# A change to a kernel

A Trainium2 kernel in raw Bass. Each change is traced through the code before it is run; then its result is given, and at the end why.

## The inputs

From the reference program:

~~~python
kernel_name = 'mk_xattn_ffn_d1_seqx_r4_b6be1d'
~~~

The reference program's inputs, by name, type and shape:

~~~text
x: float32 [8, 512, 256]
ctx_1024: float32 [8, 64, 256]
L0_xattn_Wq: float32 [256, 16, 64]
L0_xattn_bq: float32 [16, 64]
L0_xattn_Wk: float32 [256, 16, 64]
L0_xattn_bk: float32 [16, 64]
L0_xattn_Wv: float32 [256, 16, 64]
L0_xattn_bv: float32 [16, 64]
L0_xattn_Wo: float32 [16, 64, 256]
L0_xattn_bo: float32 [256]
L0_ffn_wq: float32 [256, 256]
L0_ffn_wk: float32 [256, 256]
L0_ffn_wv: float32 [256, 256]
L0_ffn_wo: float32 [256, 256]
L0_ffn_w1: float32 [256, 1024]
L0_ffn_w2: float32 [1024, 256]
L0_ffn_w3: float32 [256, 1024]
L0_ffn_attn_norm_w: float32 [256]
L0_ffn_ff_norm_w: float32 [256]
L0_ffn_moe_norm_w: float32 [256]
L0_ffn_router_w: float32 [256, 8]
L0_ffn_ew1: float32 [8, 256, 256]
L0_ffn_ew2: float32 [8, 256, 256]
L0_ffn_ew3: float32 [8, 256, 256]
~~~

## The kernel

This version passes the check below. Parts that the changes do not touch are left out, as marked.

~~~python
from contextlib import ExitStack
import concourse.bass as bass
from concourse import mybir
ALU = mybir.AluOpType
ACT = mybir.ActivationFunctionType
AX = mybir.AxisListType
F32 = mybir.dt.float32
F32R = mybir.dt.float32r
BF16 = mybir.dt.bfloat16
P = 128
B, S, D = 8, 512, 256
T = S // P
KD = D // P
CH, CHD, CK = 16, 64, 64
PAIRS = CH // 2
H, HD = 16, 16
HB = P // HD
NREP = 6
KREP = NREP * HD
MROWS = 3
G = H // 4
FF = 1024
FB = FF // P
E, EH = 8, 256
EB = EH // P
EPS = 1e-5
REG = S * B + P
MT = 2 * S * B // P + E
EW = (2 * KD + EB) * D
MASKED = -1e30
Q_PART = (0, 0, 1, 1, 0, 2)
K_PART = (0, 1, 0, 1, 2, 0)
PER = dict(
# ... lines 34 to 45 left out
AHEAD = dict(fd_n=1, fd_ps=1, y=1, y_out=16)
def maxima(hp):
    return [("max", hp, t) for t in range(T)]
STEPS = [
# ... lines 50 to 71 left out
def steps_of(attention, net):
    if attention:
        return [s for s in STEPS if net or s[0][0] != "f"]
    order = [("f_out_t", G - 1), ("f_o_turn",), ("f_wo",), ("f_o_norm",), ("f_h_turn",), ("fu", 0)]
    for m in range(FB):
        order += ([("fu", m + 1)] if m + 1 < FB else []) + [("fd", m)]
    return order + [("f_end",), ("f_scale",)]
EARLY = 5 * T
SHIFTS = ((0, 8), (8, 12), (12, 16))
def up_banks(b, m):
    return (0, 1) if b is None and m % 2 else (4, 5)
def score_segments(j):
    order = (0, 1, 3, 2) if j % 2 == 0 else (2, 0, 1, 3)
    at = j * 1280
    found = []
    for kb in order:
        n = S - kb * P
        found.append((kb, at, n))
        at += n
    return found
def xattn_ffn(nc, A, out):
    per = PER
    counted = {}
    with ExitStack() as ctx:
        def sb(name, shape, dt=F32):
            return ctx.enter_context(nc.sbuf_tensor(name, shape, dt))
        def sem(name):
            return ctx.enter_context(nc.semaphore(name))
# ... lines 100 to 107 left out
        fin = {n: sem("fin_" + n) for n in ("pair_free", "gates", "mix", "sum", "sq", "eps", "ri", "scaled", "y", "y_free")}
        got = [sem(f"got{i}") for i in range(2)]
        y_in = [sem(f"y_in{i}") for i in range(2)]
# ... lines 111 to 126 left out
        mw_bc = sb("mw_bc", [P, D])
# ... lines 128 to 151 left out
        def part(a, n):
            return room[:, a:a + n]
# ... lines 154 to 195 left out
        scaled = gT[:, :, :].rearrange("p i n -> p (i n)").rearrange("p (t d) -> p t d", t=T)
# ... lines 197 to 222 left out
        gate_all = sb("gate_all", [P, B * T * 2])
# ... lines 224 to 230 left out
        ri = sb("ri", [P, 2, T])
# ... lines 232 to 238 left out
        pair = room[:, 0:2 * T * 2 * D].rearrange("p (i t k d) -> p i t k d", i=2, t=T, k=2)
        mixed = room[:, 4096:4096 + 2 * T * D].rearrange("p (i t d) -> p i t d", i=2, t=T)
        y_sb = room[:, 6144:6144 + 2 * T * D].rearrange("p (i t d) -> p i t d", i=2, t=T)
        squares_e = room[:, 8192:8192 + 2 * T * D].rearrange("p (i t d) -> p i t d", i=2, t=T)
        gate_now = sb("gate_now", [P, 2, T * 2])
        ss_e = sb("ss_e", [P, 2, T])
        se_e = sb("se_e", [P, 2, T])
        ri_e = sb("ri_e", [P, 2, T])
        ps = ctx.enter_context(nc.psum_tensor("ps", [P, 8 * 512], F32))
        def bank(i, n=512, at=0):
            return ps[:, i * 512 + at:i * 512 + at + n]
        def internal(name, shape, dt=F32):
            return nc.dram_tensor(name, shape, dt, kind="Internal").ap()
# ... lines 252 to 258 left out
        def done(ins, name, n=1):
            counted[name] = counted.get(name, 0) + n
            return ins.then_inc(sems[name], n)
        def need(eng, b, name, k):
            eng.wait_ge(sems[name], b * per[name] + k + AHEAD.get(name, 0))
        def before(eng, b, name):
            if not (isinstance(b, int) and b == 0):
                eng.wait_ge(sems[name], b * per[name] + AHEAD.get(name, 0))
        def carry_wait():
            nc.vector.memset(spare[:, :], 0.0)
        def in_batches(eng, walk, before_last=lambda: None):
            walk(0, None)
            with eng.Fori(1, B, 1) as b:
                walk(b, b - 1)
            before_last()
            walk(None, B - 1)
        def walked(b, c):
            return steps_of(b is not None, c is not None)
        def in_tiles(eng, walk, peeled=1):
            for q in range(peeled):
                walk(q, q == 0, False)
            with eng.Fori(peeled, MT // 4 - 1, 1) as q:
                walk(q, False, False)
            walk(MT // 4 - 1, False, True)
        x_v = A["x"].rearrange("b (t p) d -> b p t d", p=P)
        o_v = out.rearrange("b (t p) d -> b p t d", p=P)
        def at_batch(v, b):
            return v[b:b + 1, :, :, :].rearrange("a p t d -> p (a t) d") if isinstance(b, int) else v[bass.ds(b, 1), :, :, :].rearrange("a p t d -> p (a t) d")
        def span(b, n):
            return slice(b * n, (b + 1) * n) if isinstance(b, int) else bass.ds(b * n, n)
        block = ctx.enter_context(nc.Block())
        @block.sync
        def _(sp):
            def load_x(b):
                before(sp, b, "xb")
                before(sp, b, "xn1")
                done(sp.dma_start(xin[:, :, :], at_batch(x_v, b)), "x_in", 16)
# ... lines 296 to 310 left out
            def load_late_weights():
                for dst, src in ((wq, "L0_ffn_wq"), (wk, "L0_ffn_wk")):
                    sp.dma_start(dst[:, :, :], A[src].rearrange("(k p) n -> p k n", p=P)).then_inc(p0["w_late"], 16)
                sp.dma_start(wv[:, :, 0:D], A["L0_ffn_wv"].rearrange("(k p) n -> p k n", p=P)).then_inc(p0["w_late"], 16)
                sp.dma_start(wv[:, :, D:D + E], A["L0_ffn_router_w"].rearrange("(k p) n -> p k n", p=P)).then_inc(p0["w_late"], 16)
                for dst, src in ((wo, "L0_ffn_wo"), (w13_in[0], "L0_ffn_w1"), (w13_in[1], "L0_ffn_w3"), (w2, "L0_ffn_w2")):
                    sp.dma_start(dst[:, :, :], A[src].rearrange("(k p) n -> p k n", p=P)).then_inc(p0["w_late"], 16)
                for dst, src in ((aw_bc, "L0_ffn_attn_norm_w"), (fw_bc, "L0_ffn_ff_norm_w"), (mw_bc, "L0_ffn_moe_norm_w")):
                    sp.dma_start(dst[:, :], A[src].partition_broadcast(P)).then_inc(p0["w_late"], 16)
            def batch(b, c):
# ... lines 321 to 352 left out
                if c is not None:
                    need(sp, c, "y", 1)
                    done(sp.dma_start(at_batch(y_d, c), yb[:, :, :]), "y_out", 16)
            def tiles(q, is_first, is_last):
                for i in range(4):
                    row = sp.value_load(table[0:1, 1, span(q * 4 + i, 1)], min_val=0, max_val=E * REG)
                    if not is_first:
                        sp.wait_ge(moe["xT_ps"], q * 4 + i - 3)
                        sp.sem_inc(moe["xs_free"], 1)
                    sp.dma_start(xs[:, i, :], xs_d[bass.ds(row, P), :]).then_inc(xs_in[i], 16)
# ... lines 363 to 388 left out
            def load_pair(n, i):
                sp.dma_start(pair[:, i, :, :, :].rearrange("p t k d -> p t (k d)"), at_batch(pairs_v, n)).then_inc(got[i], 16)
            for i in range(2):
                load_pair(i, i)
            for i in range(2):
                sp.dma_start(y_sb[:, i, :, :], at_batch(y_d, i)).then_inc(y_in[i], 16)
            with sp.Fori(0, B // 2 - 1, 1) as q:
                for i in range(2):
                    sp.wait_ge(fin["mix"], q * 2 + i + 1)
                    sp.sem_inc(fin["pair_free"], 1)
                    load_pair(q * 2 + i + 2, i)
                for i in range(2):
                    sp.wait_ge(fin["y"], q * 2 + i + 1)
                    sp.sem_inc(fin["y_free"], 1)
                    sp.dma_start(at_batch(o_v, q * 2 + i), y_sb[:, i, :, :]).then_inc(o_out[i], 16)
                for i in range(2):
                    sp.wait_ge(o_out[i], q * 16 + 16)
                    sp.sem_inc(fin["y_free"], 1)
                    sp.dma_start(y_sb[:, i, :, :], at_batch(y_d, q * 2 + i + 2)).then_inc(y_in[i], 16)
            for i in range(2):
                sp.wait_ge(fin["y"], B - 1 + i)
                sp.dma_start(at_batch(o_v, B - 2 + i), y_sb[:, i, :, :]).then_inc(o_out[i], 16)
            for i in range(2):
                sp.wait_ge(o_out[i], 16 * (B // 2))
        @block.gpsimd
        def _(pool):
# ... lines 415 to 452 left out
            def carry_wait():
                g.tensor_tensor(spare_p[:, :], neg_half[:, 0:1], neg_half[:, 0:1], ALU.mult)
            def batch(b, c):
                steps = {"pool_a": 0, "pool_f": 0}
                def rsqrt(n, dst, src, over, name, count, ve):
                    k, w = steps[count], src.shape[-1]
                    steps[count] += 1
                    done(g.tensor_tensor(ve[:, k, 0:w], src, eps[:, over, 0:w], ALU.add), count)
                    need(pool, n, count, k + 1)
                    done(g.tensor_tensor(dst, ve[:, k, 0:w], neg_half[:, 0:w], ALU.pow), name)
                def crossed(t):
                    need(pool, b, "mv2", t + 1)
                    rsqrt(b, rs2[:, t:t + 1], mv2[:, t, 1:2], 0, "rstd2", "pool_a", ve_a)
                for step in walked(b, c):
# ... lines 467 to 469 left out
                    elif step[0] == "f_wo":
                        for i in range(2):
                            need(pool, c, "wo_sq", i + 1)
                        rsqrt(c, ri[:, 0, :], ss[:, 0, :], 1, "wo_ri", "pool_f", ve_f)
                    elif step[0] == "f_o_norm":
                        need(pool, c, "wo_n", 2)
# ... lines 476 to 480 left out
                    elif step[0] == "x_bias":
# ... lines 482 to 484 left out
                        done(g.tensor_tensor(x1[:, :, :], xin[:, :, :], bo_bc[:, :].unsqueeze(1).to_broadcast([P, T, D]), ALU.add), "xb")
                    elif step[0] == "sum":
                        t = step[1]
                        need(pool, b, "sc_rec", t + 1)
                        v = s_sb[:, t % 2, :].rearrange("p (h k) -> p h k", h=CH)
                        done(g.tensor_tensor(v, v, crec[:, t % 2, :].unsqueeze(2).to_broadcast([P, CH, CK]), ALU.mult), "sc_nrm")
                    elif step[0] == "cv":
                        crossed(step[1])
# ... lines 493 to 505 left out
                    elif step[0] == "f_end":
                        need(pool, c, "fd_sq", 1)
                        rsqrt(c, ri[:, 1, :], ss[:, 1, :], 1, "fd_ri", "pool_f", ve_f)
                        need(pool, c, "fd_n", 1)
                        need(pool, c, "yb", 1)
                        done(g.tensor_tensor(yb[:, :, :], yb[:, :, :], scaled, ALU.add), "y")
            in_batches(pool, batch)
            def tiles(q, is_first, is_last):
                for i in range(4):
                    t = q * 4 + i
                    g.tensor_copy(ids_off[:, i:i + 1], spare_off[:, span(t, 1)]).then_inc(moe["ids_off"], 1)
                    pool.wait_ge(moe["ids_off"], t + 1)
                    pool.wait_ge(ids_in[i], q * 16 + 16)
                    g.tensor_tensor(ids_u[:, i:i + 1], ids_in_sb[:, i:i + 1], ids_off[:, i:i + 1], ALU.add).then_inc(moe["ids"], 1)
                    pool.wait_ge(moe["ids"], t + 1)
                    pool.wait_ge(moe["eo"], t + 1)
                    carry_wait()
                    g.indirect_dma_start(pair_d, bass.IndirectOffsetOnAxis(ids_u[:, i:i + 1], 0), eo[:, i, :], None).then_inc(eo_out[i], 16)
            pool.wait_ge(moe["table"], 3)
            in_tiles(pool, tiles)
            for i in range(4):
                pool.wait_ge(eo_out[i], 16 * (MT // 4))
            with pool.Fori(0, B // 2, 1) as q:
                for i in range(2):
                    n = q * 2 + i
                    pool.wait_ge(fin["sq"], n + 1)
                    g.tensor_tensor(se_e[:, i, :], ss_e[:, i, :], eps[:, 1, :], ALU.add).then_inc(fin["eps"], 1)
                    pool.wait_ge(fin["eps"], n + 1)
                    g.tensor_tensor(ri_e[:, i, :], se_e[:, i, :], neg_half[:, :], ALU.pow).then_inc(fin["ri"], 1)
        @block.tensor
        def _(pe):
# ... lines 537 to 561 left out
            def v_at(kb, h):
                return (kb * H + h) * (HD + 1)
            def batch(b, c):
                def turn(n, src, banks, waits, name):
                    for t2 in range(2):
                        for w, count in waits(t2):
                            need(pe, n, w, count)
                        for k in range(KD):
                            for t in (2 * t2, 2 * t2 + 1):
                                last = tr(bank(banks[t2], P, (k * 2 + t % 2) * P), src[:, t, k * P:(k + 1) * P], ident[:, :])
                        done(last, name)
                def out_t(n, grp):
                    need(pe, n, "av_sb", grp + 1)
                    if grp:
                        need(pe, n, "o_nrm", grp)
                    if grp < 2:
                        need(pe, n, "mT_sb", grp + 2)
                    for t in range(T):
                        last = tr(bank(5, P, t * P), av[:, t * P:(t + 1) * P], ident[:, :])
                    done(last, "avT_ps")
                for step in walked(b, c):
# ... lines 583 to 587 left out
                    elif kind == "m_build":
                        need(pe, b, "kv_in", 64)
                        for i in range(4):
# ... lines 591 to 593 left out
                            for a in range(4):
                                pa = half * 4 + a
                                last = mm(bank(i, P, a * P), wqT[:, pa, k * P:(k + 1) * P], k_bd[:, pa, :], start=True, stop=True)
                            done(last, "m_ps")
                    elif kind == "bqk":
                        need(pe, b, "bq", 1)
                        for i in range(2):
                            need(pe, b, ("m_act", "m_dve")[i], 1)
                            for a in range(4):
                                pa = i * 4 + a
                                last = mm(bank(i, P, a * P), bq_bc[:, pa, :], k_bd[:, pa, :], start=True, stop=True)
                            done(last, "bqk_ps")
                    elif kind == "vw":
                        for i in range(4):
# ... lines 608 to 611 left out
                            for a in range(2):
                                last = mm(bank(2 + i % 2, D, a * D), v_bd[:, 2 * i + a, :], wo_c[:, 2 * i + a, :], start=True, stop=True)
                            done(last, "vw_ps")
                    elif kind == "cs":
# ... lines 616 to 660 left out
                    elif kind == "slots":
                        need(pe, b, "mask", 1)
                        need(pe, b, "v_sb", T)
                        mb = maskb[:, :, :].rearrange("p t e -> p (t e)")
                        mm(bank(0, T * E), before_b[:, :], mb, start=True, stop=True)
                        done(mm(bank(0, T * E, T * E), ones_b[:, :], mb, start=True, stop=True), "rank_ps")
                    elif kind == "max":
                        hp, t = step[1:]
# ... lines 669 to 678 left out
                        for i in range(2):
# ... lines 680 to 682 left out
                            else:
                                o = 6 + i
                                need(pe, b, "a_max", 2 * nmax - EARLY + i - (1 if nmax > EARLY else i))
                                if nmax == EARLY and c is not None:
                                    need(pe, c, "fd_n", 1)
                            mm(bank(o, n), q_rep[0:KREP, h, t * P:n], k_rep[0:KREP, h, 0:n], start=True, stop=False)
                            last = mm(bank(o, P, t * P), ident_b[:, :], mask_qk[:, :], start=False, stop=True)
                            if i or nmax >= EARLY:
                                done(last, "a_ps")
# ... lines 692 to 702 left out
                    elif kind == "score":
# ... lines 704 to 713 left out
                        for j in range(4):
                            for kb, at, w in score_segments(j):
# ... lines 716 to 718 left out
                                mm(ps[:, o:o + w], k_rep[0:KREP + MROWS, 4 * grp + j, kb * P:(kb + 1) * P],
                                   q_rep[0:KREP + MROWS, 4 * grp + j, kb * P:S], start=True, stop=False, skip_group_check=True)
                                last = mm(ps[:, o:o + P], ident_b[:, :], mask_kq[:, :], start=False, stop=True, skip_group_check=True)
                        done(last, "b_ps")
                    elif kind == "value":
# ... lines 724 to 729 left out
                        for kb in range(T):
                            for j in range(4):
                                at = [a for k, a, _ in score_segments(j) if k == kb][0]
                                w = S - kb * P
                                last = mm(ps[32 * j:32 * j + 32, 4 * 512 + kb * P:5 * 512], v_aug[:, v_at(kb, 4 * grp + j):v_at(kb, 4 * grp + j) + 32],
                                          prob[:, grp % 2, at:at + w], start=(kb == 0), stop=(kb == T - 1),
                                          skip_group_check=True, tile_position=(0, 32 * j))
                        done(last, "av_ps")
                    elif kind == "out_t":
# ... lines 739 to 765 left out
                    elif kind == "fd":
                        m = step[1]
                        need(pe, c, "fu_g", m + 1)
                        for t in range(T):
                            last = mm(bank((6, 7)[t // 2], D, t % 2 * D), gT[:, m % 2, t * P:(t + 1) * P], w2[:, m, :],
                                      start=(m == 0 and t % 2 == 0), stop=(m == FB - 1), skip_group_check=True)
                        done(last, "fd_ps")
            in_batches(pe, batch)
            pe.wait_ge(sems["b_exp"], B * per["b_exp"])
            pe.wait_ge(moe["table"], 2)
            pe.wait_ge(moe["ew_in"], 16 * 3 * E)
            def tiles(q, is_first, is_last):
                def turn_x(t, i):
                    pe.wait_ge(xs_in[i % 4], (q + i // 4) * 16 + 16)
                    if not (is_first and i < 2):
                        pe.wait_ge(moe["xT"], t - 1)
                    for k in range(KD):
                        last = tr(bank(i % 2, P, k * P), xs[:, i % 4, k * P:(k + 1) * P], ident[:, :])
                    last.then_inc(moe["xT_ps"], 1)
                def up(t, i):
                    at = pe.value_load(table[0:1, 0, span(t, 1)], min_val=0, max_val=(E - 1) * EW)
                    pe.wait_ge(moe["xT"], t + 1)
                    if not (is_first and i < 2):
                        pe.wait_ge(moe["g"], t - 1)
                    for k in range(KD):
                        last = mm(bank(2 + i % 2), xsT[:, i % 2, k * P:(k + 1) * P], ew[:, bass.ds(at + k * 2 * D, 2 * D)], start=(k == 0), stop=(k == KD - 1))
                    last.then_inc(moe["up_ps"], 1)
                def turn_g(t, i):
                    pe.wait_ge(moe["g"], t + 1)
                    if not (is_first and i < 2):
                        pe.wait_ge(moe["gT"], t - 1)
                    for k in range(EB):
                        last = tr(bank(4 + i % 2, P, k * P), e_g[:, i % 2, k * P:(k + 1) * P], ident[:, :])
                    last.then_inc(moe["gT_ps"], 1)
                def down(t, i):
                    at = pe.value_load(table[0:1, 0, span(t, 1)], min_val=0, max_val=(E - 1) * EW)
                    pe.wait_ge(moe["gT"], t + 1)
                    if not (is_first and i < 2):
                        pe.wait_ge(moe["eo"], t - 1)
                    for m in range(EB):
                        last = mm(bank(6 + i % 2, D), e_gT[:, i % 2, m * P:(m + 1) * P], ew[:, bass.ds(at + KD * 2 * D + m * D, D)], start=(m == 0), stop=(m == EB - 1))
                    last.then_inc(moe["dn_ps"], 1)
                if is_first:
                    turn_x(0, 0)
                for i in range(4):
                    t = q * 4 + i
                    up(t, i)
                    if is_first and i == 2:
                        pe.wait_ge(sems["fd_n"], B + AHEAD["fd_n"])
                    if not (is_first and i == 0):
                        turn_g(t - 1, (i - 1) % 4 + (0 if i else 8))
                    if not (is_last and i == 3):
                        turn_x(t + 1, i + 1)
                    if not (is_first and i < 2):
                        down(t - 2, (i - 2) % 4 + (0 if i > 1 else 8))
                if is_last:
# ... lines 822 to 826 left out
        def _(act):
            fn = nc.scalar.activation
            for i in range(6):
                act.wait_ge(p0["tr_ps"], i + 1)
                src = bank(i)
                if i < 2:
                    fn(ctxT[:, i, :], src, ACT.Copy).then_inc(p0["tr_sb"], 1)
                else:
                    k, a0 = (i - 2) // 2, (i - 2) % 2 * 4
                    fn(wqT[:, a0:a0 + 4, k * P:(k + 1) * P], src.rearrange("p (a n) -> p a n", a=4), ACT.Copy).then_inc(p0["tr_sb"], 1)
            for i in range(2 * PAIRS):
                act.wait_ge(p0["kv_ps"], i + 1)
# ... lines 839 to 842 left out
                if i % 2 == 0:
                    fn(kv_st[:, i % 4, :], bank(6 + i % 2), ACT.Identity, bias=bk[:, i // 2:i // 2 + 1], scale=CHD ** -0.5).then_inc(p0["kv_sb"], 1)
                else:
                    fn(kv_st[:, i % 4, :], bank(6 + i % 2), ACT.Identity, bias=bv[:, i // 2:i // 2 + 1]).then_inc(p0["kv_sb"], 1)
            act.wait_ge(p0["kv_sb"], 16)
            def batch(b, c):
                def spread(n, dst, banks, src_name, name):
                    for t2 in range(2):
                        need(act, n, src_name, t2 + 1)
                        done(fn(dst[:, :, t2 * 2 * P:(t2 + 1) * 2 * P], bank(banks[t2]).rearrange("p (k n) -> p k n", k=KD), ACT.Copy), name)
                for step in walked(b, c):
                    kind = step[0]
                    if kind == "x_turn":
                        spread(b, xnT, (2, 3), "xT1", "xnT")
                    elif kind == "m_build":
# ... lines 858 to 860 left out
                        for i in (0, 2):
                            need(act, b, "m_ps", i + 1)
                            done(fn(m_sb[:, i // 2, 0:512], bank(i), ACT.Copy), "m_act")
                    elif kind == "bqk":
                        for i in range(2):
                            need(act, b, "bqk_ps", i + 1)
                            done(fn(bqk[:, i * 512:(i + 1) * 512], bank(i), ACT.Copy), "bqk_sb")
                    elif kind == "vw":
                        for i in range(4):
                            need(act, b, "vw_ps", i + 1)
                            done(fn(vw[:, 2 * i:2 * i + 2, :], bank(2 + i % 2).rearrange("p (a n) -> p a n", a=2), ACT.Copy), "vw_sb")
                    elif kind == "exp":
                        t = step[1]
                        need(act, b, "sc_sub", t + 1)
                        done(fn(s_sb[:, t % 2, :], s_sb[:, t % 2, :], ACT.Exp), "sc_exp")
                    elif kind == "ct":
                        t = step[1]
                        for half in range(2):
                            need(act, b, "pT_ps", 2 * t + half + 1)
                            if t >= 2:
                                need(act, b, "pv_ps", t - 1)
                            done(fn(pT[:, t % 2, half * 512:(half + 1) * 512], bank(2 + half), ACT.Copy), "pT_sb")
                    elif kind == "x2_turn":
                        spread(b, xn2T, (2, 3), "xT2", "xn2T")
                    elif kind == "qk":
                        before(act, b, "k_out")
                        for a in range(4):
                            need(act, b, "qk_ps", a + 1)
                            done(fn(parts[0][:, a, :], bank(a), ACT.Copy, scale=(HD ** -0.5 if a < 2 else 1.0)), "part1")
                            if a >= 1:
                                need(act, b, "rest1", a)
                                done(fn(parts[1][:, a - 1, :], rest[:, (a - 1) % 2, :], ACT.Copy), "part2")
                        if c is None:
                            act.wait_ge(p0["w_late"], 16 * 11)
                            for w, src in zip((w1, w3), w13_in):
                                fn(w[:, 0, :, :], src, ACT.Copy).then_inc(p0["split_hi"], 1)
                        need(act, b, "rest1", 4)
                        done(fn(parts[1][:, 3, :], rest[:, 1, :], ACT.Copy), "part2")
                    elif kind == "v":
                        for t in range(T):
                            need(act, b, "lg", t + 1)
                            done(fn(v_heads[:, t, :, 0:HD], bank(t, D).rearrange("p (h d) -> p h d", h=H), ACT.Copy), "v_sb")
                    elif kind == "route":
                        need(act, b, "gmax", 1)
                        done(fn(g_b, g_a, ACT.Exp), "gexp")
                    elif kind == "score":
                        grp, u = step[1:]
                        n = grp * 5 + u
                        need(act, b, "b_ps", n + 1)
                        if u == 0 and grp >= 2:
                            need(act, b, "av_ps", grp - 1)
                        done(fn(prob[:, grp % 2, u * 1024:(u + 1) * 1024], ps[:, n % 2 * 1024:n % 2 * 1024 + 1024], ACT.Exp), "b_exp")
                    elif kind == "value":
                        grp = step[1]
                        need(act, b, "av_ps", grp + 1)
                        if grp:
                            need(act, b, "avT_ps", grp)
                        done(fn(av[:, :], bank(4), ACT.Copy), "av_sb")
                    elif kind == "f_o_turn":
                        spread(c, oT, (6, 7), "oT_ps", "oT_sb")
                    elif kind == "f_wo":
                        for i in range(2):
                            need(act, c, "wo_ps", i + 1)
                            for t in (2 * i, 2 * i + 1):
                                last = fn(squares[:, t, :], bank((6, 7)[i], D, t % 2 * D), ACT.Square, accum_out=ss[:, 0, t:t + 1])
                            done(last, "wo_sq")
                    elif kind == "f_h_turn":
                        spread(c, hT[:, 0, :, :], (6, 7), "hT_ps", "hT_sb")
                    elif kind == "fu":
                        m = step[1]
                        need(act, c, "fu_ps", m + 1)
                        if m >= 2:
                            need(act, c, "fu_g", m - 1)
                        done(fn(th[:, m % 2, :], bank(up_banks(b, m)[0]), ACT.Tanh, scale=0.5), "fu_th")
                    elif kind == "f_end":
                        need(act, c, "fd_ps", FB)
                        need(act, c, "fu_g", FB)
                        for t in range(T):
                            last = fn(squares[:, t, :], bank((6, 7)[t // 2], D, t % 2 * D), ACT.Square, accum_out=ss[:, 1, t:t + 1])
                        done(last, "fd_sq")
            in_batches(act, batch)
            def tiles(q, is_first, is_last):
                def x_out(t, i):
                    act.wait_ge(moe["xT_ps"], t + 1)
                    if not (is_first and i < 2):
                        act.wait_ge(moe["up_ps"], t - 1)
                    fn(xsT[:, i % 2, :], bank(i % 2, D), ACT.Copy).then_inc(moe["xT"], 1)
                def eo_copy(t, i, sent):
                    if sent is not None:
                        act.wait_ge(eo_out[i], sent * 16)
                    row = act.value_load(table[0:1, 1, span(t, 1)], min_val=0, max_val=E * REG)
                    act.dma_start(ids_in_sb[:, i:i + 1], ids_d[bass.ds(row, P), :]).then_inc(ids_in[i], 16)
                    act.wait_ge(moe["dn_ps"], t + 1)
                    fn(eo[:, i, :], bank(6 + i % 2, D), ACT.Copy).then_inc(moe["eo"], 1)
                if is_first:
                    x_out(0, 0)
                for i in range(4):
                    t = q * 4 + i
                    act.wait_ge(moe["up_ps"], t + 1)
                    if not (is_first and i < 2):
                        act.wait_ge(moe["u"], t - 1)
                    fn(e_th[:, i % 2, :], bank(2 + i % 2, D), ACT.Tanh, scale=0.5).then_inc(moe["th"], 1)
                    if not (is_last and i == 3):
                        x_out(t + 1, i + 1)
                    if i >= 2:
                        eo_copy(t - 2, i - 2, None if is_first else q)
                    elif not is_first:
                        eo_copy(t - 2, i + 2, None if isinstance(q, int) and q == 1 else q - 1)
                if is_last:
                    eo_copy(t - 1, 2, q)
                    eo_copy(t, 3, q)
            act.wait_ge(moe["zero"], 16 * 2 * (E + 1))
            act.wait_ge(sems["scat"], B * per["scat"])
            in_tiles(act, tiles, 2)
            def square(n, i):
                act.wait_ge(fin["mix"], n + 1)
                for t in range(T):
                    last = fn(squares_e[:, i, t, :], mixed[:, i, t, :], ACT.Square, accum_out=ss_e[:, i, t:t + 1])
                last.then_inc(fin["sq"], 1)
            with act.Fori(0, B // 2, 1) as q:
                for i in range(2):
                    square(q * 2 + i, i)
        @block.vector
        def _(dve):
            v = nc.vector
            dve.wait_ge(p0["bias_ps"], 1)
            for i, (dst, scale) in enumerate(((bq, 1.0), (bk, CHD ** -0.5), (bv, 1.0))):
                v.tensor_scalar(dst[:, :], bank(7, PAIRS, i * PAIRS), scale, None, ALU.mult).then_inc(p0["bk"], 1)
            dve.wait_ge(p0["bk"], 3)
            dve.wait_ge(p0["const"], 9)
            dve.wait_ge(p0["iota"], 9)
            at = 0
            for dst, n, scale in ((e_less, E, 1.0), (e_row, E, REG / 4), (tile_at, S * B // P, 1.0), (tile_no, MT, 1.0),
                                  (pad_ids, E + 1, 1.0), (ids_all, 2 * B * T, 1.0)):
                v.tensor_scalar(dst[:, :], iotas[:, at:at + n], scale, None, ALU.mult).then_inc(p0["const"], 1)
                at += n
            dve.wait_ge(p0["const"], 15)
            n_link = [0]
            def chain(ins):
                n_link[0] += 1
                ins.then_inc(moe["table_step"], 1)
                dve.wait_ge(moe["table_step"], n_link[0])
            def make_table():
                dve.wait_ge(sems["slot"], B)
                counts = ahead[:, 0, :]
                v.tensor_tensor(n_tiles[:, :], counts, e_row[:, :], ALU.add).then_inc(moe["table_step"], 1)
                n_link[0] += 1
                dve.wait_ge(moe["table_step"], n_link[0])
                v.tensor_copy(zero_row[:, :], n_tiles[:, :]).then_inc(moe["table"], 1)
                dve.wait_ge(moe["table"], 1)
                chain(v.tensor_tensor(cmp_j[:, :, :], counts.unsqueeze(2).to_broadcast([P, E, S * B // P]),
                                      tile_at[:, :].unsqueeze(1).to_broadcast([P, E, S * B // P]), ALU.is_gt))
                chain(v.tensor_reduce(n_tiles[:, :], cmp_j[:, :, :], AX.X, ALU.add))
                chain(v.memset(first[:, 0:1], 0.0))
                for e in range(E):
                    chain(v.tensor_tensor(first[:, e + 1:e + 2], first[:, e:e + 1], n_tiles[:, e:e + 1], ALU.add))
                total = first[:, E:E + 1]
                tile_c, expert, start, row = (t_a[:, i, :] for i in range(4))
                chain(v.tensor_scalar(start, tile_no[:, :], 1.0, total, ALU.add, ALU.min))
                chain(v.tensor_scalar(tile_c, start, -1.0, None, ALU.add))
                by_expert = [P, MT, E]
                starts = first[:, 0:E].unsqueeze(1).to_broadcast(by_expert)
                chain(v.tensor_tensor(begun[:, :, :], tile_c.unsqueeze(2).to_broadcast(by_expert), starts, ALU.is_ge))
                chain(v.tensor_reduce(expert, begun[:, :, :], AX.X, ALU.add))
                chain(v.tensor_tensor(begun[:, :, :], begun[:, :, :], starts, ALU.mult))
                chain(v.tensor_reduce(start, begun[:, :, :], AX.X, ALU.max))
                chain(v.tensor_scalar(expert, expert, -1.0, None, ALU.add))
                chain(v.tensor_tensor(row, tile_c, start, ALU.subtract))
                chain(v.tensor_scalar(row, row, float(P), None, ALU.mult))
                chain(v.scalar_tensor_tensor(row, expert, float(REG), row, ALU.mult, ALU.add))
                chain(v.tensor_scalar(table[:, 0, :], expert, float(EW), None, ALU.mult))
                chain(v.tensor_scalar(start, tile_no[:, :], total, None, ALU.is_lt))
                chain(v.tensor_scalar(row, row, -float(E * REG), None, ALU.add))
                chain(v.tensor_tensor(row, row, start, ALU.mult))
                v.tensor_scalar(table[:, 1, :], row, float(E * REG), None, ALU.add).then_inc(moe["table"], 1)
                chain(v.tensor_scalar(start, tile_no[:, :], total, None, ALU.is_ge))
                chain(v.tensor_tensor(start, start, tile_no[:, :], ALU.mult))
                v.tensor_scalar(spare_off[:, :], start, float(P), None, ALU.mult).then_inc(moe["table"], 1)
            def batch(b, c):
                links = [0]
                def link(ins):
                    links[0] += 1
                    done(ins, "dve_step")
                    need(dve, b, "dve_step", links[0])
                def per_tile(x):
                    return x.unsqueeze(2).to_broadcast([P, T, E])
                def per_expert(x):
                    return x.unsqueeze(1).to_broadcast([P, T, E])
                def out_t(n, grp):
                    need(dve, n, "avT_ps", grp + 1)
                    t4 = bank(5).rearrange("p (t j c) -> p t j c", t=T, j=4)
                    done(v.reciprocal(orec[:, :, :], t4[:, :, :, HD]), "o_rec")
                    need(dve, n, "o_rec", grp + 1)
                    done(v.tensor_tensor(o_tok[:, :, grp * 64:(grp + 1) * 64].rearrange("p t (j d) -> p t j d", j=4), t4[:, :, :, 0:HD],
                                         orec[:, :, :].unsqueeze(3).to_broadcast([P, T, 4, HD]), ALU.mult), "o_nrm")
                def normed(t):
                    need(dve, b, "rstd2", t + 1)
                    if t == 0 and c is not None:
                        need(dve, c, "hT_ps", 2)
                        need(dve, c, "yb", 1)
                    done(v.tensor_scalar(xn[:, t, :], x1[:, t, :], mv2[:, t, 0:1], rs2[:, t:t + 1], ALU.subtract, ALU.mult), "xn2")
                for step in walked(b, c):
                    kind = step[0]
                    if kind == "x_norm":
# ... lines 1065 to 1076 left out
                        for t in range(T):
                            last = v.tensor_scalar(xh[:, t, :], xin[:, t, :], mv1[:, t, 0:1], rs1[:, t:t + 1], ALU.subtract, ALU.mult)
                        done(last, "xn1")
                    elif kind == "x_turn":
# ... lines 1081 to 1090 left out
                    elif kind == "cs":
# ... lines 1092 to 1102 left out
                        done(v.tensor_tensor(s3, s3, cmax[:, t % 2, :].unsqueeze(2).to_broadcast([P, CH, CK]), ALU.subtract), "sc_sub")
                    elif kind == "sum":
                        t = step[1]
                        need(dve, b, "sc_exp", t + 1)
# ... lines 1107 to 1126 left out
                    elif kind == "qk":
                        if c is None:
                            dve.wait_ge(p0["w_late"], 16 * 11)
                            for w in (aw_bc, fw_bc, mw_bc):
                                v.tensor_scalar(w[:, :], w[:, :], float(D) ** 0.5, None, ALU.mult).then_inc(p0["norms"], 1)
                            dve.wait_ge(p0["norms"], 3)
                        for a in range(4):
                            need(dve, b, "part1", a + 1)
                            if a >= 2:
                                need(dve, b, "part3", a - 1)
                            done(v.scalar_tensor_tensor(rest[:, a % 2, :], bank(a), (HD ** -0.5 if a < 2 else 1.0), parts[0][:, a, :], ALU.mult, ALU.subtract), "rest1")
                    elif kind == "v":
                        for t in range(T):
# ... lines 1140 to 1145 left out
                    elif kind == "route":
# ... lines 1147 to 1151 left out
                        link(v.reciprocal(g1[:, 2, :], g1[:, 1, :]))
                        link(v.tensor_tensor(g_a, g_b, per_tile(g1[:, 2, :]), ALU.mult))
                        for k, (probs, one) in enumerate(((g_a, mask1), (g_b, mask2))):
                            link(v.tensor_reduce(gate_b[:, :, k], probs, AX.X, ALU.max))
                            link(v.tensor_tensor(g_c, probs, per_tile(gate_b[:, :, k]), ALU.is_equal))
                            link(v.tensor_tensor(g_c, g_c, per_expert(e_less[:, :]), ALU.mult))
                            link(v.tensor_reduce(g1[:, 3 + k, :], g_c, AX.X, ALU.min))
                            link(v.tensor_tensor(one, per_expert(e_less[:, :]), per_tile(g1[:, 3 + k, :]), ALU.is_equal))
                            if k == 0:
                                link(v.scalar_tensor_tensor(g_b, mask1, -2.0, g_a, ALU.mult, ALU.add))
                        done(v.tensor_tensor(maskb[:, :, :], mask1, mask2, ALU.add), "mask")
                        done(v.tensor_copy(gate_all[:, span(b, 2 * T)], gate_b[:, :, :].rearrange("p t k -> p (t k)")), "slot_copy")
                    elif kind == "slots":
                        need(dve, b, "rank_ps", 1)
                        count = bank(0, T * E, T * E).rearrange("p (t e) -> p t e", t=T)
                        for t in range(T):
                            link(v.tensor_tensor(ahead[:, t + 1, :], ahead[:, t, :], count[:, t, :], ALU.add))
                        link(v.tensor_tensor(pos, ahead[:, 0:T, :], bank(0, T * E).rearrange("p (t e) -> p t e", t=T), ALU.add))
                        link(v.tensor_tensor(pos, pos, per_expert(e_row[:, :]), ALU.add))
                        for k, one in enumerate((mask1, mask2)):
                            link(v.tensor_tensor(g_c, pos, one, ALU.mult))
                            link(v.tensor_reduce(idx_f[:, :, k], g_c, AX.X, ALU.add))
                        before(dve, b, "scat")
                        link(v.tensor_copy(idx_u[:, :], idx_f[:, :, :].rearrange("p t k -> p (t k)")))
                        link(v.tensor_copy(ahead[:, 0, :], ahead[:, T, :]))
                        done(v.tensor_copy(ids_now[:, :], ids_all[:, span(b, 2 * T)]), "slot")
                    elif kind == "max":
                        hp, t = step[1:]
                        nmax = hp * T + t
                        if nmax < EARLY:
                            need(dve, b, "a_ps", nmax + 1)
                            o = nmax % 2 * 1024
                            pair_ps = ps[:, o:o + 1024].rearrange("p (i n) -> p i n", i=2)[:, :, 0:(t + 1) * P]
                            done(v.tensor_reduce(nm[:, t, 2 * hp:2 * hp + 2], pair_ps, AX.X, ALU.max, negate=True), "a_max")
                        else:
                            for i in range(2):
                                need(dve, b, "a_ps", 2 * nmax - EARLY + i + 1)
                                done(v.tensor_reduce(nm[:, t, 2 * hp + i:2 * hp + i + 1], bank(6 + i, (t + 1) * P), AX.X, ALU.max, negate=True), "a_max")
                    elif kind == "shift_parts":
                        i = step[1]
# ... lines 1192 to 1213 left out
                    elif kind == "f_o_norm":
                        need(dve, c, "wo_ri", 1)
                        need(dve, c, "oT_ps", 2)
                        for i in range(2):
                            for t in (2 * i, 2 * i + 1):
                                last = v.scalar_tensor_tensor(o_tok[:, t, :], bank((6, 7)[i], D, t % 2 * D), ri[:, 0, t:t + 1], aw_bc[:, :], ALU.mult, ALU.mult)
                            done(last, "wo_n")
                    elif kind == "fu":
                        m = step[1]
                        need(dve, c, "fu_th", m + 1)
                        if m == 0:
                            before(dve, c, "y")
                            if b is not None:
                                need(dve, b, "xT1", 2)
                        done(v.scalar_tensor_tensor(th[:, m % 2, :], th[:, m % 2, :], 1.0, bank(up_banks(b, m)[0]), ALU.add, ALU.mult), "fu_u")
                        need(dve, c, "fu_u", m + 1)
                        if m >= 2:
                            need(dve, c, "fd_ps", m - 1)
                        else:
                            before(dve, c, "fd_ps")
                        done(v.scalar_tensor_tensor(gT[:, m % 2, :], th[:, m % 2, :], 0.5, bank(up_banks(b, m)[1]), ALU.mult, ALU.mult), "fu_g")
                    elif kind == "f_scale":
                        need(dve, c, "fd_ri", 1)
                        for t in range(T):
                            last = v.scalar_tensor_tensor(scaled[:, t, :], bank((6, 7)[t // 2], D, t % 2 * D), ri[:, 1, t:t + 1], fw_bc[:, :], ALU.mult, ALU.mult)
                        done(last, "fd_n")
            in_batches(dve, batch, make_table)
            def tiles(q, is_first, is_last):
                def g_out(t, i):
                    dve.wait_ge(moe["gT_ps"], t + 1)
                    if not (is_first and i < 2):
                        dve.wait_ge(moe["dn_ps"], t - 1)
                    v.tensor_copy(e_gT[:, i % 2, :], bank(4 + i % 2, D)).then_inc(moe["gT"], 1)
                for i in range(4):
                    t = q * 4 + i
                    if not (is_first and i == 0):
                        g_out(t - 1, (i - 1) % 4 + (0 if i else 8))
                    dve.wait_ge(moe["th"], t + 1)
                    v.scalar_tensor_tensor(e_uu[:, i % 2, :], e_th[:, i % 2, :], 1.0, bank(2 + i % 2, D), ALU.add, ALU.mult).then_inc(moe["u"], 1)
                    dve.wait_ge(moe["u"], t + 1)
                    if not (is_first and i < 2):
                        dve.wait_ge(moe["gT_ps"], t - 1)
                    v.scalar_tensor_tensor(e_g[:, i % 2, :], e_uu[:, i % 2, :], 0.5, bank(2 + i % 2, D, D), ALU.mult, ALU.mult).then_inc(moe["g"], 1)
                if is_last:
                    g_out(t, 3)
            in_tiles(dve, tiles)
            dve.wait_ge(moe["dn_ps"], MT)
            with dve.Fori(0, B // 2, 1) as q:
                for i in range(2):
                    n = q * 2 + i
                    v.tensor_copy(gate_now[:, i, :], gate_all[:, span(n, 2 * T)]).then_inc(fin["gates"], 1)
                    dve.wait_ge(fin["gates"], n + 1)
                    dve.wait_ge(got[i], q * 16 + 16)
                    for t in range(T):
                        last = v.tensor_scalar(mixed[:, i, t, :], pair[:, i, t, 0, :], gate_now[:, i, 2 * t:2 * t + 1], None, ALU.mult)
                    last.then_inc(fin["sum"], 1)
                    dve.wait_ge(fin["sum"], n + 1)
                    for t in range(T):
                        last = v.scalar_tensor_tensor(mixed[:, i, t, :], pair[:, i, t, 1, :], gate_now[:, i, 2 * t + 1:2 * t + 2], mixed[:, i, t, :], ALU.mult, ALU.add)
                    last.then_inc(fin["mix"], 1)
                for i in range(2):
                    n = q * 2 + i
                    dve.wait_ge(fin["ri"], n + 1)
                    for t in range(T):
                        last = v.scalar_tensor_tensor(mixed[:, i, t, :], mixed[:, i, t, :], ri_e[:, i, t:t + 1], mw_bc[:, :], ALU.mult, ALU.mult)
                    last.then_inc(fin["scaled"], 1)
                    dve.wait_ge(fin["scaled"], n + 1)
                    dve.wait_ge(y_in[i], q * 16 + 16)
                    v.tensor_tensor(y_sb[:, i, :, :], y_sb[:, i, :, :], mixed[:, i, :, :], ALU.add).then_inc(fin["y"], 1)
        assert counted == {n: 2 * x for n, x in per.items()}, [(n, counted.get(n), 2 * per[n]) for n in per if counted.get(n) != 2 * per[n]]
_INS = ['x', 'ctx_1024', 'L0_xattn_Wq', 'L0_xattn_bq', 'L0_xattn_Wk', 'L0_xattn_bk', 'L0_xattn_Wv', 'L0_xattn_bv',
        'L0_xattn_Wo', 'L0_xattn_bo', 'L0_ffn_wq', 'L0_ffn_wk', 'L0_ffn_wv', 'L0_ffn_wo', 'L0_ffn_w1', 'L0_ffn_w2',
        'L0_ffn_w3', 'L0_ffn_attn_norm_w', 'L0_ffn_ff_norm_w', 'L0_ffn_moe_norm_w', 'L0_ffn_router_w', 'L0_ffn_ew1',
        'L0_ffn_ew2', 'L0_ffn_ew3']
def kernel(**inputs):
    import numpy as np
    import concourse.bacc as bacc
    from concourse.bass_utils import run_bass_kernel_spmd
    nc = bacc.Bacc("TRN2", target_bir_lowering=False, num_devices=1, dynamic_dma_scratch_size=8192)
    arrays, args = {}, {}
    for name in _INS:
        a = np.ascontiguousarray(inputs[name])
        arrays[f"in_{name}"] = a
        args[name] = nc.dram_tensor(f"in_{name}", a.shape, mybir.dt.from_np(a.dtype), kind="ExternalInput").ap()
    out = nc.dram_tensor("out_x", (B, S, D), F32, kind="ExternalOutput").ap()
    xattn_ffn(nc, args, out)
    r = run_bass_kernel_spmd(nc, [arrays], core_ids=[0])
    return r.results[0]["out_x"]
~~~

## The check

Each version is built for the chip and then run in the instruction-level simulator with its race detector on. The run must end, and the outputs must be finite and agree with the reference within bounds. A version can fail by a data race, a semaphore race, a deadlock, NaN or inf, wrong values, a read of memory that it has not written, or a refusal by the build. The simulator fills memory that was never written with NaN and refuses most reads of bytes that still belong to an earlier tile.

## Change 1, to the kernel above

~~~diff
--- before.py
+++ after.py
@@ -972,14 +972,25 @@
             act.wait_ge(moe["zero"], 16 * 2 * (E + 1))
             act.wait_ge(sems["scat"], B * per["scat"])
             in_tiles(act, tiles, 2)
+            def first_result(n, i, count):
+                act.wait_ge(fin["gates"], n + 1)
+                act.wait_ge(got[i], count * 16)
+                for t in range(T):
+                    last = fn(pair[:, i, t, 0, :], pair[:, i, t, 0, :], ACT.Copy, scale=gate_now[:, i, 2 * t:2 * t + 1])
+                last.then_inc(fin["sum"], 1)
             def square(n, i):
                 act.wait_ge(fin["mix"], n + 1)
                 for t in range(T):
                     last = fn(squares_e[:, i, t, :], mixed[:, i, t, :], ACT.Square, accum_out=ss_e[:, i, t:t + 1])
                 last.then_inc(fin["sq"], 1)
-            with act.Fori(0, B // 2, 1) as q:
+            first_result(0, 0, 1)
+            first_result(1, 1, 1)
+            with act.Fori(1, B // 2, 1) as q:
                 for i in range(2):
-                    square(q * 2 + i, i)
+                    square(q * 2 - 2 + i, i)
+                    first_result(q * 2 + i, i, q + 1)
+            for i in range(2):
+                square(B - 2 + i, i)
         @block.vector
         def _(dve):
             v = nc.vector
@@ -1258,28 +1269,44 @@
                     g_out(t, 3)
             in_tiles(dve, tiles)
             dve.wait_ge(moe["dn_ps"], MT)
-            with dve.Fori(0, B // 2, 1) as q:
-                for i in range(2):
-                    n = q * 2 + i
-                    v.tensor_copy(gate_now[:, i, :], gate_all[:, span(n, 2 * T)]).then_inc(fin["gates"], 1)
-                    dve.wait_ge(fin["gates"], n + 1)
-                    dve.wait_ge(got[i], q * 16 + 16)
-                    for t in range(T):
-                        last = v.tensor_scalar(mixed[:, i, t, :], pair[:, i, t, 0, :], gate_now[:, i, 2 * t:2 * t + 1], None, ALU.mult)
-                    last.then_inc(fin["sum"], 1)
-                    dve.wait_ge(fin["sum"], n + 1)
-                    for t in range(T):
-                        last = v.scalar_tensor_tensor(mixed[:, i, t, :], pair[:, i, t, 1, :], gate_now[:, i, 2 * t + 1:2 * t + 2], mixed[:, i, t, :], ALU.mult, ALU.add)
-                    last.then_inc(fin["mix"], 1)
-                for i in range(2):
-                    n = q * 2 + i
-                    dve.wait_ge(fin["ri"], n + 1)
-                    for t in range(T):
-                        last = v.scalar_tensor_tensor(mixed[:, i, t, :], mixed[:, i, t, :], ri_e[:, i, t:t + 1], mw_bc[:, :], ALU.mult, ALU.mult)
-                    last.then_inc(fin["scaled"], 1)
-                    dve.wait_ge(fin["scaled"], n + 1)
-                    dve.wait_ge(y_in[i], q * 16 + 16)
-                    v.tensor_tensor(y_sb[:, i, :, :], y_sb[:, i, :, :], mixed[:, i, :, :], ALU.add).then_inc(fin["y"], 1)
+            def gates(n, i, is_first=False):
+                if not is_first:
+                    dve.wait_ge(fin["mix"], n - 1)
+                v.tensor_copy(gate_now[:, i, :], gate_all[:, span(n, 2 * T)]).then_inc(fin["gates"], 1)
+            def mix(n, i, is_first=False):
+                dve.wait_ge(fin["sum"], n + 1)
+                if not is_first:
+                    dve.wait_ge(fin["y"], n - 1)
+                for t in range(T):
+                    last = v.scalar_tensor_tensor(mixed[:, i, t, :], pair[:, i, t, 1, :], gate_now[:, i, 2 * t + 1:2 * t + 2], pair[:, i, t, 0, :], ALU.mult, ALU.add)
+                last.then_inc(fin["mix"], 1)
+            def finish(n, i):
+                dve.wait_ge(fin["ri"], n + 1)
+                for t in range(T):
+                    last = v.scalar_tensor_tensor(mixed[:, i, t, :], mixed[:, i, t, :], ri_e[:, i, t:t + 1], mw_bc[:, :], ALU.mult, ALU.mult)
+                last.then_inc(fin["scaled"], 1)
+                dve.wait_ge(fin["scaled"], n + 1)
+                dve.wait_ge(y_in[i], (n - i) * 8 + 16)
+                v.tensor_tensor(y_sb[:, i, :, :], y_sb[:, i, :, :], mixed[:, i, :, :], ALU.add).then_inc(fin["y"], 1)
+            gates(0, 0, True)
+            gates(1, 1, True)
+            mix(0, 0, True)
+            gates(2, 0)
+            mix(1, 1, True)
+            finish(0, 0)
+            gates(3, 1)
+            mix(2, 0)
+            finish(1, 1)
+            with dve.Fori(2, B // 2, 1) as q:
+                gates(q * 2, 0)
+                mix(q * 2 - 1, 1)
+                finish(q * 2 - 2, 0)
+                gates(q * 2 + 1, 1)
+                mix(q * 2, 0)
+                finish(q * 2 - 1, 1)
+            mix(B - 1, 1)
+            finish(B - 2, 0)
+            finish(B - 1, 1)
         assert counted == {n: 2 * x for n, x in per.items()}, [(n, counted.get(n), 2 * per[n]) for n in per if counted.get(n) != 2 * per[n]]
 _INS = ['x', 'ctx_1024', 'L0_xattn_Wq', 'L0_xattn_bq', 'L0_xattn_Wk', 'L0_xattn_bk', 'L0_xattn_Wv', 'L0_xattn_bv',
         'L0_xattn_Wo', 'L0_xattn_bo', 'L0_ffn_wq', 'L0_ffn_wk', 'L0_ffn_wv', 'L0_ffn_wo', 'L0_ffn_w1', 'L0_ffn_w2',
~~~

### Trace

1. Hunks in order.
 - ACT gains `first_result(n, i, count)`: it waits on `gates` and `got[i]`, scales `pair[:, i, t, 0, :]` in place by `gate_now`, and increments `sum`.
 - The ACT loop becomes two `first_result` calls, then q=1..3 of `square`/`first_result` twice, then `square(6)` and `square(7)`.
 - The DVE loop becomes `gates`, `mix`, `finish`: a prologue, a loop q=2..3, and an epilogue. `mix` reads `pair` k=0 in place of `mixed`.
 - Waits moved or added: `mix >= n-1` before a gate copy, `y >= n-1` before `mix`, and `y_in[i] >= (n-i)*8+16`. The DVE waits on `gates` and `got` go.
 - SP and Pool are untouched, and no buffer is new.

2. Coverage, with B=8 and T=4.
 - ACT `first_result` runs 0, 1, then (2,3), (4,5), (6,7). `square` runs 0..5 in the loop and 6, 7 after it.
 - DVE gates: 0,1,2,3, then q=2: 4,5, q=3: 6,7.
 - DVE mix: 0,1,2, then q=2: 3,4, q=3: 5,6, then 7.
 - DVE finish: 0,1, then q=2: 2,3, q=3: 4,5, then 6,7.
 - Each n occurs once and in rising order, so the (n+1)th increment of `gates`, `sum`, `mix`, `scaled` and `y` belongs to n. The parity i equals n mod 2 in every call, `mix(q*2-1, 1)` and `mix(B-1, 1)` included.

3. DMA counts. `got[i]` receives 16 at the start and one more 16 for each of SP's three trips, so 64 in all. `first_result(q*2+i, i, q+1)` waits for 32, 48 and 64 at q=1,2,3, and the first two calls wait for 16. For `y_in`, n=0 and n=1 give 16, n=2 and n=3 give 32, n=4 and n=5 give 48, n=6 and n=7 give 64. SP loads y the same four times per slot. All waits ask for full multiples, as the Trainium skill's DMA page requires.

4. Does the first trip deadlock? DVE issues gates(0), gates(1), then mix(0) waits `sum >= 1`. ACT has gates 1 and got[0] at 16, so it increments `sum`. gates(2) needs `mix >= 1`, which mix(0) gave. mix(1) needs `sum >= 2`, which ACT gives without any further DVE event. finish(0) needs `ri >= 1`: ACT's next item is square(0) on `mix >= 1`, and Pool follows. gates(3) needs `mix >= 2`. mix(2) needs `sum >= 3` and `y >= 1`; ACT's first_result(2) needs gates 3 and got[0] at 32. SP issued that load after `mix >= 1`, ahead of its waits on `y`. finish(1) needs `ri >= 2`, from square(1), which ACT runs after first_result(2). This closes.

5. The middle trip is the harder one, since SP waits on `y` in program order. SP trip 0 waits for y 1 and 2, reached by finish(0) and finish(1), then loads y 2 and 3. SP trip 1 needs mix 3 (already met) and mix 4. mix(3) needs first_result(3): gates 4 is done and pair 3 came from SP trip 0. So pairs 4 and 5 are issued. SP then waits y 3: finish(2) needs `y_in[0] >= 32`, issued at the end of trip 0. For y 4, finish(3) stands behind mix(4), which needs pair 4, already issued. SP trip 2 repeats this: mix 5 and 6, pairs 6 and 7, y 5 and 6, where finish(5) is behind mix(6) and pair 6 is present. The tail: mix(7), finish(6), finish(7) meet SP's final waits `B - 1 + i` = 7, 8. No cycle appears.

6. Is `gate_now[:, 0, :]` overwritten by gates(2) while ACT still reads it for n=0? The write follows `dve.wait_ge(fin["mix"], n - 1)` = 1. mix(0) began after `sum >= 1`, which is attached to ACT's last read. DVE's own reads in mix(0) are complete at mix 1. At n=4 the wait is 3, mix(2). Both readers are covered.

7. Removing DVE's wait on `gates` raises a same-engine read-after-write question, since the Trainium skill's VectorE page warns that DRAIN does not make one safe for a per-partition scalar. mix(n) reads `gate_now` after `sum >= n+1`; ACT incremented that after waiting `gates >= n+1`, attached to the copy. The completion reaches DVE through ACT. The same chain carries `got[i]`, so `pair` k=1 is also landed when DVE reads it.

8. `pair` k=0 is now both written by ACT and refilled by DMA. First load: ACT waits on `got`. Then mix(n) waits on `sum`, and SP refills only at `mix >= n+1`. Hence the DMA follows ACT's in-place writes and DVE's reads. Each in-place ACT op has identical input and output patterns, element by element, with distinct t regions. Only the last of four carries the increment; ACT's queue is strict FIFO on the skill's PSUM page, and the four writes are on one engine with the increment attached to its final one.

9. `mixed[:, i]` rotation. mix(2) overwrites slot 0 after `y >= 1`, attached to finish(0)'s `tensor_tensor`, the last reader. square(0) also read it, but finish(0) waited `ri >= 1`, behind `sq`. mix(3) waits y 2; mix(7) waits y 6, finish(5). For n=0 and n=1 no earlier use in this phase exists, and the first DVE write still follows `moe["dn_ps"]` at MT and the `got` chain.

10. Small buffers. `ss_e[:, i]` is rewritten by square(n) after `mix >= n+1`, hence after y n-1, hence after ri n-1, whose chain includes Pool's read. `se_e` and `ri_e` are rewritten by Pool after `sq >= n+1`, whose chain includes finish(n-2)'s read of `ri_e`. `squares_e` is only written by ACT.

11. finish(n) reads `mixed` after `ri >= n+1`, which chains from `mix >= n+1`. The second op waits on `scaled`. `y_sb` is loaded after `o_out` and `y`, unchanged, and `y_in` is waited before the add.

12. Can two increments meet one wait ambiguously? `gates`, `mix`, `y` and `scaled` rise only from DVE in order, `sum` and `sq` only from ACT. The next `got[0]` increment is issued after mix 1, which is behind ACT's wait for 16. `y_in[0]`'s next one is behind finish(0)'s wait.

13. Operand legality. `fn(..., ACT.Copy, scale=gate_now[:, i, 2 * t:2 * t + 1])` takes an fp32 `[P, 1]` SBUF scale, which the ScalarE page allows as a pointer operand; bias is left at the default. That page describes pointer scale generally and does not single out Copy with one, so a small builder risk stays. DVE's `scalar_tensor_tensor` has SBUF inputs both starting at partition 0.

14. Values. ACT yields pair0 * gate0, DVE adds pair1 * gate1: the former sum, in fp32. Column indices 2t and 2t+1 are kept. ACT's affine is fp32 with single rounding, so differences would be negligible.

15. The left-out lines of SP before `load_pair` are not altered, and ACT's new writes come after `got`. Forecast: the version should pass. The riskiest new access is the `gate_now` copy running ahead; `dve.wait_ge(fin["mix"], n - 1)` closes it, together with `dve.wait_ge(fin["sum"], n + 1)` in `mix`.

Verdict before the run: it passes the check (chance of passing: 92 in 100).

### Result

The version passed the check.

## Why change 1 passed

A near version failed with a data race:

~~~text
RaceCondition: Single-core race (core 0)
WRITE(gate_now) without proper synchronization with prior op READ(gate_now) which is DVE instruction #1768, but this WRITE is only synchronized with DVE instructions through #1766.
Prior Instruction I-6007 : DVE TensorScalarPtr wait:S[fin_sum]>=1 out=[dt.float32@room_set+4096:[[18432, 128], [1, 256]]] in=[dt.float32@room_set+256:[[18432, 128], [1, 256]], dt.float32@gate_now_set+1:[[16, 128], [1, 1]], dt.float32@room_set:[[18432, 128], [1, 256]]] op0=AluOpType.mult reverse0=False op1=AluOpType.add reverse1=False apply_transpose=False is_tensor_scalar_addr=False is_scalar_tensor_tensor=True is_tensor_tensor_scan=False negate_second_output=False 
[cut]
~~~

From that version to this one:

~~~diff
--- before.py
+++ after.py
@@ -1270,5 +1270,7 @@
             in_tiles(dve, tiles)
             dve.wait_ge(moe["dn_ps"], MT)
-            def gates(n, i):
+            def gates(n, i, is_first=False):
+                if not is_first:
+                    dve.wait_ge(fin["mix"], n - 1)
                 v.tensor_copy(gate_now[:, i, :], gate_all[:, span(n, 2 * T)]).then_inc(fin["gates"], 1)
             def mix(n, i, is_first=False):
@@ -1287,6 +1289,6 @@
                 dve.wait_ge(y_in[i], (n - i) * 8 + 16)
                 v.tensor_tensor(y_sb[:, i, :, :], y_sb[:, i, :, :], mixed[:, i, :, :], ALU.add).then_inc(fin["y"], 1)
-            gates(0, 0)
-            gates(1, 1)
+            gates(0, 0, True)
+            gates(1, 1, True)
             mix(0, 0, True)
             gates(2, 0)
~~~

The easiest place to break was slot 0 of `gate_now`. It is refilled for n=2 while two engines use the n=0 gates: ACT as the scale in `first_result`, DVE as the scalar in `mix`. The write in `gates(2, 0)` is kept right by `dve.wait_ge(fin["mix"], n - 1)`, which is `mix >= 1`. That increment sits on the last of the four ops of `mix(0)`. `mix(0)` itself starts only after `sum >= 1`, so ACT's reads are covered too. In the loop `gates(4)` waits for 3, the increment of `mix(2)`.

The near version lacks exactly this wait. Its message names the prior read I-6007, DVE #1768, waiting `S[fin_sum]>=1`, with output at room +4096, inputs at room +256 and room +0, and scalar at `gate_now` +1. That is the t=0 op of `mix(0)`. The cut message does not print the writer; it is likely the copy of `gates(2, 0)`. Its order was known only through #1766, likely the copy of `gates(0, 0)`, reached through ACT's `sum`.

The deciding rule comes from the message: a DVE write after a DVE read of the same bytes needs proper synchronization, here a semaphore wait, since queue order does not count. The skill's warning concerns read-after-write on one engine, so it does not itself state this case.

The slot counts, the `y >= n - 1` wait on `mixed`, and SP's loads are consistent for all eight n.

On a chip. No chip run of this version is shown, and a pass in the simulator leaves that open.

The trace in hindsight. The forecast was right. Step 6 decided it: it asked whether `gates(2)` overwrites gates still being read, and closed both readers with the `mix` wait, the same line whose absence raced in the near version. Recounted: `got` ends at 64 per slot, `y_in` waits are 16, 32, 48, 64, `gates(4)` waits for 3, `mix(7)` for `y` 6, and SP's last waits are 7 and 8. The result settles the doubt in step 13 about a Copy with a pointer scale as far as build and simulator go, and step 14's expectation that the values stay within bounds. Step 15 notes left-out SP lines, on which the verdict does not rest.

To carry over. When a per-partition scalar buffer is refilled ahead of time in a rotated DVE loop, find a semaphore wait that covers the last read of that slot on every engine, DVE's own reads included; the checker does not accept queue order for a DVE write after a DVE read.
